# A change to a kernel

A Trainium2 kernel in raw Bass for eight cores. Each change is traced through the code before it is run; then its result is given, and at the end why.

## The inputs

From the reference program:

~~~python
kernel_name = 'mk_seq_preln_d1_jaxref_1024_ba9121'
def setup_inputs(seed: int = 0):
    np.random.seed(seed)
    _w = jnp.asarray
    def _L0_attn_setup():
        import jax, jax.numpy as jnp
        import numpy as np
        EPS = 1e-08
        def elu_feature_map(x):
            return jax.nn.elu(x) + 1.0
        key = jax.random.key(seed)
        ks = jax.random.split(key, 5)
        B, S, D = (2, 4096, 1024)
        scale = 1.0 / np.sqrt(D).astype(np.float32)
        x = jax.random.normal(ks[0], (B, S, D), dtype=jnp.float32)
        Wq = jax.random.normal(ks[1], (D, D), dtype=jnp.float32) * scale
        Wk = jax.random.normal(ks[2], (D, D), dtype=jnp.float32) * scale
        Wv = jax.random.normal(ks[3], (D, D), dtype=jnp.float32) * scale
        Wo = jax.random.normal(ks[4], (D, D), dtype=jnp.float32) * scale
        return {'x': x, 'Wq': Wq, 'Wk': Wk, 'Wv': Wv, 'Wo': Wo}
    _L0_attn_in = _L0_attn_setup()
    def _L0_ffn_setup():
        import jax, jax.numpy as jnp
        import numpy as np
        DIM, E, K, H = (1024, 8, 2, 4096)
        key = jax.random.key(seed)
        ks = jax.random.split(key, 5)
        s_in = 1.0 / np.sqrt(DIM)
        s_h = 1.0 / np.sqrt(H)
        return {'x': jax.random.normal(ks[0], (4, 2048, DIM), dtype=jnp.float32), 'Wr': jax.random.normal(ks[1], (DIM, E), dtype=jnp.float32) * s_in, 'W1': jax.random.normal(ks[2], (E, DIM, H), dtype=jnp.float32) * s_in, 'b1': jnp.zeros((E, H), dtype=jnp.float32), 'W2': jax.random.normal(ks[3], (E, H, DIM), dtype=jnp.float32) * s_h, 'b2': jnp.zeros((E, DIM), dtype=jnp.float32)}
    _L0_ffn_in = _L0_ffn_setup()
    _d = {
        "L0_attn_x": _L0_attn_in["x"],
        "L0_attn_Wq": _L0_attn_in["Wq"],
        "L0_attn_Wk": _L0_attn_in["Wk"],
        "L0_attn_Wv": _L0_attn_in["Wv"],
        "L0_attn_Wo": _L0_attn_in["Wo"],
        "L0_ffn_Wr": _L0_ffn_in["Wr"],
        "L0_ffn_W1": _L0_ffn_in["W1"],
        "L0_ffn_b1": _L0_ffn_in["b1"],
        "L0_ffn_W2": _L0_ffn_in["W2"],
        "L0_ffn_b2": _L0_ffn_in["b2"],
    }
    _x0 = _d["L0_attn_x"]
    _d["L0_attn_x"] = jax.random.normal(jax.random.fold_in(jax.random.key(seed), 1), (4, 4096, 1024), dtype=_x0.dtype)
    del _x0
    return _d
~~~

## The kernel

This version passes the check below. Parts that the changes do not touch are left out, as marked.

~~~python
import contextlib
import numpy as np
import concourse.bass as bass
import concourse.mybir as mybir
from concourse import bacc
from concourse.bass_utils import run_bass_kernel_spmd
F32 = mybir.dt.float32
BF16 = mybir.dt.bfloat16
U32 = mybir.dt.uint32
AF = mybir.ActivationFunctionType
ALU = mybir.AluOpType
AX = mybir.AxisListType
LN_EPS = 1e-5
ATTN_EPS = 1e-8
D, T, HID, E = 1024, 2048, 4096, 8
KC = D // 128
# ... lines 17 to 34 stand in the diff
    x_all = dram("x_all", [2 * NP, 128, D])
    wqkvo = dram("wqkvo", [4, KC, 128, D])
    w12 = dram("w12", [E * HC * 128, 2 * D])
    b12 = dram("b12", [E * 128, 64])
    wr_in = dram("wr_in", [128, KC, 8])
    cst_in = dram("cst_in", [128, C_ALL])
# ... lines 41 to 44 left out
    tab0 = dram("tab0", [BS, ROWW], U32)
    y = dram("y", [TR, D], F32, "ExternalOutput")
    tab = dram("tab", [TABR, ROWW], U32, "Internal")
    xn2 = dram("xn2", [TR, 2 * D], BF16, "Internal")
    es = contextlib.ExitStack()
    sbuf = lambda name, shape, dt=F32: es.enter_context(nc.sbuf_tensor(name, shape, dt))
    sem = lambda name: nc.alloc_semaphore(name=name)
    sems = lambda name, n: [nc.alloc_semaphore(name=f"{name}{i}") for i in range(n)]
    cst = sbuf("cst", [128, C_ALL])
    idf = sbuf("idf", [128, 128])
    idb = sbuf("idb", [128, 128], BF16)
    um = sbuf("um", [128, 128])
    slt = sbuf("slt", [128, 128], BF16)
    one = sbuf("one", [128, 128], BF16)
    wrhl = sbuf("wrhl", [128, KC, 16], BF16)
    bst = sbuf("bst", [128, 4, 6])
    mom = sbuf("mom", [128, 2, 12])
    lgt = sbuf("lgt", [128, 8, 8])
    rsc = sbuf("rsc", [128, 12])
    mbf = sbuf("mbf", [128, 8], BF16)
    base = sbuf("base", [128, 8])
    posu = sbuf("posu", [128, 2, 2], U32)
    trow = sbuf("trow", [128, 2, 2, ROWW], U32)
    den = sbuf("den", [128, 2, 8])
    gate = cst[:, C_GATE:C_GATE + 1]
    iop = cst[:, C_IOP:C_IOP + 1]
    aes = contextlib.ExitStack()
    asb = lambda name, shape, dt=F32: aes.enter_context(nc.sbuf_tensor(name, shape, dt))
    wkv = asb("wkv", [128, 2, 2, KC, D], BF16)
    wqo = asb("wqo", [128, 2, 2, KC, D], BF16)
    xr = asb("xr", [128, 3, D])
    xn = asb("xn", [128, D])
    xhl = asb("xhl", [128, 2, D], BF16)
    xT = asb("xT", [128, 2, KC, 128], BF16)
    qtm = asb("qtm", [128, D])
    ktm = asb("ktm", [128, D])
# ... lines 81 to 86 left out
    ahl = asb("ahl", [128, 2, D], BF16)
    aT = asb("aT", [128, 2, KC, 128], BF16)
    x2hl = asb("x2hl", [128, 2, D], BF16)
    x2T = asb("x2T", [128, 2, KC, 128], BF16)
    aes.close()
    att = qtm
    xTa = am[:, 0:8, :].rearrange("p h t -> p (h t)").bitcast(BF16).rearrange("p (a k t) -> p a k t", a=2, k=KC)
    zero = am[:, 8:16, :].rearrange("p h t -> p (h t)")
    wqo_f = wqo[:, :, :, :, :].rearrange("p a b k d -> p (a b k d)").bitcast(F32)
# ... lines 96 to 123 stand in the diff
    d_x = sems("d_x", 3)
    d_kv = sems("d_kv", 2 * KC)
    d_qo = sems("d_qo", 2)
    d_ys = sems("d_ys", 3)
    d_xn, d_zero, d_tab0 = sem("d_xn"), sem("d_zero"), sem("d_tab0")
    a_wh, v_wl = sem("a_wh"), sem("v_wl")
    v_var, a_sd, v_xn = sem("v_var"), sem("a_sd"), sem("v_xn")
    v_var2, a_sd2, v_xn2 = sem("v_var2"), sem("a_sd2"), sem("v_xn2")
    a_xh, v_xl, p_xt, a_xT, v_xT = (sem(n) for n in ("a_xh", "v_xl", "p_xt", "a_xT", "v_xT"))
    p_elu, a_exp, v_elu = sem("p_elu"), sem("a_exp"), sem("v_elu")
    p_v, a_v, v_ones = sem("p_v"), sem("a_v"), sem("v_ones")
    p_st, a_S = sem("p_st"), sem("a_S")
    p_qt, a_qT, v_qT = sem("p_qt"), sem("a_qT"), sem("v_qT")
    p_kt, a_kT, v_kT = sem("p_kt"), sem("a_kT"), sem("v_kT")
    p_sc, v_mk = sem("p_sc"), sem("v_mk")
    p_ou, v_ou = sem("p_ou"), sem("v_ou")
    a_ah, v_al, p_at, a_aT, v_aT = (sem(n) for n in ("a_ah", "v_al", "p_at", "a_aT", "v_aT"))
    p_wo, v_wo = sem("p_wo"), sem("v_wo")
    a_x2h, v_x2l, p_x2t, a_x2T, v_x2T = (sem(n) for n in ("a_x2h", "v_x2l", "p_x2t", "a_x2T", "v_x2T"))
    p_rl, v_rl, v_dif, a_e2, v_M = (sem(n) for n in ("p_rl", "v_rl", "v_dif", "a_e2", "v_M"))
    p_rk, v_rk, v_row = sem("p_rk"), sem("v_rk"), sem("v_row")
    d_sc = sems("d_sc", 2)
    v_chain, v_exp, v_map = sem("v_chain"), sem("v_exp"), sem("v_map")
    d_tb, d_bb, d_xg = sem("d_tb"), sem("d_bb"), sem("d_xg")
# ... lines 148 to 160 stand in the diff
            def proj(bank, xt, w, h, first=None):
                for k in range(KC):
                    if first is not None:
                        pe.wait_ge(a_wh, first + k + 1)
                        pe.wait_ge(v_wl, first + k + 1)
                    for a, b in ((0, 0), (0, 1), (1, 0)):
                        i = pe.matmul(pb[bank][:, :], xt[:, a, k, :], w[:, b, k, h * 512:(h + 1) * 512],
                                      start=(k == 0 and a + b == 0), stop=(k == KC - 1 and a == 1))
                return i
            def flips(bank, src):
                for k in range(KC):
                    i = pe.transpose(ph[bank][:, k * 128:(k + 1) * 128], src[:, k * 128:(k + 1) * 128], idb[:, :])
                return i
            def flips4(bank, src):
                for k in range(4):
                    i = pe.transpose(pb[bank][:, k * 128:(k + 1) * 128], src[:, k * 128:(k + 1) * 128], idf[:, :])
# ... lines 177 to 182 left out
            def state(i):
# ... lines 184 to 188 left out
                for hp in range(HP):
                    for r in range(2):
                        h = 2 * hp + r
                        m = pe.matmul(pb[hp // 4][64 * r:64 * r + 64, (hp % 4) * 65:(hp % 4) * 65 + 65],
                                      ktm[:, h * 64:(h + 1) * 64], vau[:, h, :],
                                      start=(i == 0 and hp % 4 == 0), stop=(i == 2 * NP - 1),
                                      skip_group_check=True)
# ... lines 196 to 224 left out
            def ranks():
                pe.matmul(pb[7][:, 0:8], slt[:, :], mbf[:, :], start=True, stop=True)
                pe.matmul(pb[7][:, 8:16], one[:, :], mbf[:, :], start=True, stop=True).then_inc(p_rk, 1)
# ... lines 228 to 247 left out
            for c in range(NP + 1):
                n0 = n_elu(c)
                live, prev, two = c < NP, c >= 1, c >= 2
# ... lines 251 to 324 left out
                if live:
# ... lines 326 to 344 left out
                if two:
                    pe.wait_ge(v_M, c - 1)
                    if not live:
# ... lines 348 to 356 left out
            pe.wait_ge(v_x2T, NP)
            pe.wait_ge(v_rl, NP - 1)
            logits()
            pe.wait_ge(v_M, NP)
# ... lines 361 to 373 stand in the diff
            pe.reg_mov(unit, 1)
# ... lines 375 to 457 stand in the diff
                act.activation(dst, src, AF.Copy).then_inc(a_wh, 1)
            def expo(bank, n):
                act.wait_ge(p_elu, n + 1)
                if n >= 2:
                    act.wait_ge(v_elu, n - 1)
                act.activation(et[:, n % 2, :], pb[bank][:, :], AF.Exp).then_inc(a_exp, 1)
            def v_evac(bank, n, scale):
                h = n % 2
                act.wait_ge(p_v, n + 1)
                act.activation(vau[:, 8 * h:8 * h + 8, 0:64], pb[bank][:, :].rearrange("p (h e) -> p h e", h=8),
                               AF.Copy, scale=scale).then_inc(a_v, 1)
# ... lines 469 to 471 left out
            def hi1(g):
# ... lines 473 to 475 left out
                act.activation(xhl[:, 0, :], xn[:, :], AF.Copy).then_inc(a_xh, 1)
            def xT_evac(g, bank):
# ... lines 478 to 480 left out
                act.activation(xTbuf(g)[:, 0], ph[bank].rearrange("p (k t) -> p k t", k=KC), AF.Copy).then_inc(a_xT, 1)
            def copy_state():
                for i in range(2):
                    for r in range(2):
                        rows = slice(64 * r, 64 * r + 64)
                        a = act.activation(sbd[rows, 4 * i:4 * i + 4, 65 * r:65 * r + 65],
                                           pb[i][rows, 0:260].rearrange("p (h e) -> p h e", h=4), AF.Copy)
                a.then_inc(a_S, 1)
            act.wait_ge(d_const, 96)
            act.activation(wrhl[:, :, 0:8], wrf[:, :, :], AF.Copy).then_inc(a_setup, 1)
# ... lines 491 to 512 left out
            for c in range(NP + 1):
                n0 = n_elu(c)
                live, prev, two = c < NP, c >= 1, c >= 2
# ... lines 516 to 521 left out
                if prev:
# ... lines 523 to 525 left out
                    act.activation(aT[:, 0], ph[6].rearrange("p (k t) -> p k t", k=KC), AF.Copy).then_inc(a_aT, 1)
                if live:
# ... lines 528 to 535 left out
                    act.activation(qT[:, 0:4, :], pb[6][:, :].rearrange("p (k t) -> p k t", k=4),
                                   AF.Copy).then_inc(a_qT, 1)
                    v_evac(2, 2 * NP + 2 * c, 1.0)
                    act.wait_ge(p_kt, 2 * c + 1)
                    act.activation(kT[:, 0:4, :], pb[6][:, :].rearrange("p (k t) -> p k t", k=4),
                                   AF.Copy).then_inc(a_kT, 1)
                if two:
# ... lines 543 to 545 left out
                    act.activation(x2T[:, 0], ph[4].rearrange("p (k t) -> p k t", k=KC), AF.Copy).then_inc(a_x2T, 1)
                if live:
# ... lines 548 to 553 left out
                if prev:
# ... lines 555 to 560 left out
                    act.activation(x2hl[:, 0, :], xn[:, :], AF.Copy).then_inc(a_x2h, 1)
                if live:
# ... lines 563 to 566 left out
                    act.activation(ahl[:, 0, :], att[:, :], AF.Copy).then_inc(a_ah, 1)
            act.wait_ge(p_x2t, 2 * NP - 1)
            act.activation(x2T[:, 0], ph[4].rearrange("p (k t) -> p k t", k=KC), AF.Copy).then_inc(a_x2T, 1)
            act.wait_ge(v_dif, NP)
            act.activation(rsc[:, 3:4], rsc[:, 2:3], AF.Exp).then_inc(a_e2, 1)
# ... lines 572 to 621 stand in the diff
            def landed(i):
                chain[0] += 1
                i.then_inc(v_chain, 1)
                dve.wait_ge(v_chain, chain[0])
            def norm(src, s, sv, sd, sx, n):
                m = lambda a: mom[:, s, a:a + 1]
                dve.bn_stats(bst[:, 2 * s, :], src[:, 0:512])
                landed(dve.bn_stats(bst[:, 2 * s + 1, :], src[:, 512:1024]))
# ... lines 630 to 634 left out
                for it in range(2):
                    landed(dve.tensor_scalar(m(5), m(col), m(2), m(col), ALU.mult, ALU.mult))
                    landed(dve.tensor_scalar(m(6), m(5), -0.5, 1.5, ALU.mult, ALU.add))
                    landed(dve.tensor_mul(m(7 + it), m(col), m(6)))
                    col = 7 + it
                dve.tensor_scalar(xn[:, :], src, m(0), m(col), ALU.subtract, ALU.mult).then_inc(sx, 1)
# ... lines 641 to 648 left out
            def xT_evac(g, bank):
# ... lines 650 to 652 left out
                dve.tensor_copy(xTbuf(g)[:, 1], ph[bank].rearrange("p (k t) -> p k t", k=KC)).then_inc(v_xT, 1)
            def split(dst_l, dst_h, src, n):
                dve.wait_ge(a_wh, n + 1)
                dve.tensor_sub(dst_l, src, dst_h).then_inc(v_wl, 1)
            def elu(bank, n, dst):
                dve.wait_ge(a_exp, n + 1)
                landed(dve.tensor_scalar_min(et[:, n % 2, :], et[:, n % 2, :], 1.0))
                dve.scalar_tensor_tensor(dst, pb[bank][:, :], 0.0, et[:, n % 2, :], ALU.max,
                                         ALU.add).then_inc(v_elu, 1)
            def x2_evac(c):
# ... lines 663 to 665 left out
                dve.tensor_copy(x2T[:, 1], ph[5].rearrange("p (k t) -> p k t", k=KC)).then_inc(v_x2T, 1)
# ... lines 667 to 696 left out
            def place(c):
# ... lines 698 to 701 left out
                landed(dve.tensor_add(L(4), base[:, :], pb[7][:, 0:8]))
                landed(dve.tensor_add(L(4), L(4), cst[:, C_OFF:C_OFF + 8]))
                landed(dve.tensor_add(base[:, :], base[:, :], pb[7][:, 8:16]))
# ... lines 705 to 707 left out
                dve.reduce_sum(R(8), L(5), axis=AX.X)
                landed(dve.reduce_sum(R(9), L(6), axis=AX.X))
# ... lines 710 to 715 left out
            dve.tensor_copy(idb[:, :], idf[:, :])
            dve.tensor_copy(vau[:, :, 64:65], gate.rearrange("p (a b) -> p a b", a=1).to_broadcast([128, NH, 1]))
# ... lines 718 to 723 left out
            for t in range(2 * KC):
                split(wkv[:, t // KC, 1, t % KC, :], wkv[:, t // KC, 0, t % KC, :], wqo_f[:, t * D:(t + 1) * D], t)
                if t == 3:
                    xT_evac(0, 7)
            for p in range(NP):
                norm1(p + 1)
                if p >= 1:
                    dve.wait_ge(p_st, p)
                elu(2, 2 * p, ktm[:, 0:512])
                lo1(p + 1)
# ... lines 734 to 740 stand in the diff
                live, prev, two = c < NP, c >= 1, c >= 2
                if live:
                    if prev:
                        dve.wait_ge(a_ah, c)
# ... lines 745 to 749 left out
                if prev:
# ... lines 751 to 753 left out
                    dve.tensor_copy(aT[:, 1], ph[7].rearrange("p (k t) -> p k t", k=KC)).then_inc(v_aT, 1)
                if live:
# ... lines 756 to 765 left out
                    dve.tensor_copy(qT[:, 4:8, :], pb[7][:, :].rearrange("p (k t) -> p k t", k=4)).then_inc(v_qT, 1)
                    dve.wait_ge(p_kt, 2 * c + 2)
                    dve.tensor_copy(kT[:, 4:8, :], pb[7][:, :].rearrange("p (k t) -> p k t", k=4)).then_inc(v_kT, 1)
# ... lines 769 to 771 left out
                def add_wo(h):
                    s = (NP + c - 1) % 3
                    cols = slice(h * 512, (h + 1) * 512)
                    dve.wait_ge(p_wo, 2 * (c - 1) + h + 1)
                    dve.tensor_add(xr[:, s, cols], xr[:, s, cols], pb[4 + h][:, :]).then_inc(v_wo, 1)
                def masks(pair):
                    dve.wait_ge(p_sc, 2 * c + pair + 1)
                    for r in range(2):
                        dve.tensor_mul(am[:, 8 * pair + r:8 * pair + 8:2, :],
                                       pb[6 + r][:, :].rearrange("p (h t) -> p h t", h=4),
                                       um[:, :].rearrange("p (o t) -> p o t", o=1).to_broadcast([128, 4, 128])
# ... lines 783 to 785 left out
                if live:
# ... lines 787 to 789 left out
                if live:
# ... lines 791 to 798 left out
                if live:
                    for i, hps in enumerate(((0, 1, 2), (3, 4, 5), (6, 7))):
                        n = 2 * len(hps)
                        o = pb[4 + i][:, 0:65 * n].rearrange("p (h e) -> p h e", h=n)
# ... lines 803 to 805 left out
                        dve.tensor_mul(att[:, hps[0] * 128:(hps[-1] + 1) * 128].rearrange("p (h e) -> p h e", h=n),
                                       o[:, :, 0:64],
                                       den[:, 1, 0:n].rearrange("p (h e) -> p h e", e=1).to_broadcast([128, n, 64])
# ... lines 809 to 814 left out
            top2(NP - 1)
            place(NP - 1)
            kk = lambda a, n: cst[:, a:a + n]
            row8 = lambda ap: ap.rearrange("p (e k) -> p e k", e=1).to_broadcast([128, 8, 8])
# ... lines 819 to 825 stand in the diff
                                      nbe[:, 7:8, 0:8].to_broadcast([128, NB, 8])))
                landed(dve.reduce_sum(B(dst), mpw[:, :, :], axis=AX.X))
                landed(dve.tensor_scalar_add(B(dst), B(dst), nbe[:, vec, 0:1]))
            dve.wait_ge(a_S, NP)
            for i in range(2):
                dve.memset(pb[i][:, :], 0.0)
# ... lines 832 to 834 left out
            landed(dve.tensor_tensor(mpe[:, :, :], col8(V(0)), row8(kk(C_K256, 8)), ALU.is_gt))
            landed(dve.reduce_sum(V(1), mpe[:, :, :], axis=AX.X))
            landed(dve.reduce_sum(nbe[:, 7, 0:1], V(1), axis=AX.X))
            landed(dve.tensor_scalar(nbe[:, 7, 1:2], nbe[:, 7, 0:1], -1.0, float(NB), ALU.mult, ALU.add))
# ... lines 839 to 841 left out
            landed(dve.scalar_tensor_tensor(V(4), kk(C_REV, 8), 2.0 ** -12, V(4), ALU.mult, ALU.add))
            landed(dve.tensor_tensor(mpe[:, :, :], row8(V(4)), col8(V(4)), ALU.is_gt))
            landed(dve.reduce_sum(V(5), mpe[:, :, :], axis=AX.X))
            landed(dve.scalar_tensor_tensor(V(1), V(5), nbe[:, 7, 1:2], V(1), ALU.is_lt, ALU.add))
# ... lines 846 to 851 left out
            landed(dve.tensor_mul(mpe[:, :, :], row8(V(1)), kk(C_LINC, 64).rearrange("p (e k) -> p e k", e=8)))
            landed(dve.reduce_sum(V(6), mpe[:, :, :], axis=AX.X))
            landed(dve.tensor_tensor(mp8[:, :, :], nbe[:, 6:7, 0:8].to_broadcast([128, NB, 8]),
                                     kk(C_BIO, NB).rearrange("p (b e) -> p b e", e=1).to_broadcast([128, NB, 8]),
                                     ALU.is_le))
            landed(dve.reduce_sum(B(0), mp8[:, :, :], axis=AX.X))
            landed(dve.tensor_mul(mpw[:, :, :], mp8[:, :, :], nbe[:, 1:2, 0:8].to_broadcast([128, NB, 8])))
            landed(dve.reduce_sum(B(1), mpw[:, :, :], axis=AX.X))
            landed(dve.tensor_scalar(B(4), B(0), float(HC * 128), iop, ALU.mult, ALU.add))
            landed(dve.tensor_tensor(wix[:, :, :], B(4).rearrange("p (b m) -> p b m", m=1).to_broadcast([128, NB, HC]),
                                     kk(C_M128, HC).rearrange("p (b m) -> p b m", b=1).to_broadcast([128, NB, HC]), ALU.add))
            landed(dve.tensor_scalar(bix[:, :], B(0), 128.0, iop, ALU.mult, ALU.add))
# ... lines 864 to 866 left out
            landed(dve.tensor_sub(B(1), kk(C_BIO, NB), B(1)))
            landed(dve.tensor_mul(B(1), B(1), B(2)))
            landed(dve.tensor_sub(B(3), B(3), B(1)))
            landed(dve.tensor_tensor(B(3), B(3), B(2), ALU.min))
            landed(dve.tensor_scalar_max(B(5), B(3), 1.0))
# ... lines 872 to 928 stand in the diff
            gp.wait_ge(d_tab0, 16)
            for c in range(NP):
                gp.wait_ge(v_row, c + 1)
                for s in range(2):
# ... lines 933 to 967 stand in the diff
            gp.wait_ge(v_map, 1)
            for par in range(2):
# ... lines 970 to 992 stand in the diff
                             (one[:, :], one_in), (wrf[:, :, :], wr_in)):
                sp.dma_start(out=dst, in_=src).then_inc(d_const, 16)
            def load_x(g):
                sp.dma_start(out=xr[:, g % 3, :], in_=x_all[g]).then_inc(d_x[g % 3], 16)
            load_x(0)
            for t in range(2 * KC):
                sp.dma_start(out=wqo_f[:, t * D:(t + 1) * D], in_=wqkvo[1 + t // KC, t % KC]).then_inc(d_kv[t], 16)
# ... lines 1000 to 1006 stand in the diff
                if p >= 2:
                    sp.wait_ge(a_wh, 2 * KC + p - 1)
                    sp.wait_ge(v_wl, 2 * KC + p - 1)
                sp.dma_start(out=stq[p % 2], in_=wqkvo[3 * (p // KC), p % KC]).then_inc(d_qo[p % 2], 16)
# ... lines 1011 to 1013 left out
            for c in range(NP + 1):
                if c >= 1:
# ... lines 1016 to 1020 left out
                    sp.dma_start(out=xn2[(c - 1) * 128:c * 128, :],
# ... lines 1022 to 1032 left out
def _stage_inputs(inputs, core):
    x = np.ascontiguousarray(np.asarray(inputs["L0_attn_x"], dtype=np.float32))
    b, half = core // 2, core % 2
    own = x[b, half * T:(half + 1) * T]
    pre = x[b, 0:T] if half == 1 else own
    cst = np.zeros((128, C_ALL), np.float32)
    cst[:, C_K256:C_K256 + 8] = np.arange(8) * float(BS)
    cst[:, C_LINC:C_LINC + 64] = np.tril(np.ones((8, 8))).reshape(-1)
    cst[:, C_BIO:C_BIO + NB] = np.arange(NB)
    cst[:, C_REV:C_REV + 8] = 8 - np.arange(8)
    cst[:, C_OFF:C_OFF + 8] = np.arange(8) * EROWS
    cst[:, C_TOK:C_TOK + NP] = np.arange(NP)[None, :] * 128 + np.arange(128)[:, None]
# ... lines 1045 to 1051 stand in the diff
    }
def _stage_weights(inputs):
    import ml_dtypes
# ... lines 1055 to 1062 stand in the diff
    tab0 = np.zeros((BS, ROWW), np.uint32)
# ... lines 1064 to 1070 stand in the diff
        "id_in": np.eye(128, dtype=np.float32),
        "slt_in": np.tril(np.ones((128, 128), np.float32), -1).T.astype(bfl),
        "one_in": np.ones((128, 128), bfl),
        "tab0": tab0,
    }
def kernel(**inputs):
# ... lines 1077 to 1085 left out
    out = np.empty((4, 4096, D), np.float32)
    for core in range(n_cores):
        b, half = core // 2, core % 2
        out[b, half * T:(half + 1) * T] = np.asarray(res.results[core]["y"])[0:T]
    return out
~~~

## The check

Each version is built for the chip and then run in the instruction-level simulator with its race detector on. The run must end, and the outputs must be finite and agree with the reference within bounds. A version can fail by a data race, a semaphore race, a deadlock, NaN or inf, wrong values, a read of memory that it has not written, or a refusal by the build. The simulator fills memory that was never written with NaN and refuses most reads of bytes that still belong to an earlier tile. The race detector takes semaphore waits and drains, with what follows from them, as order. Queue order serves between TensorE's matmuls and transposes, except in the row-tile case below; on another engine it does not order a compute instruction's write after an earlier compute instruction's read, whatever the distance. It also counts as data races, when nothing orders them, two engines on one PSUM bank and 32-partition quadrant, reads included; two matmuls from different row tiles of one tiling mode into one bank and quadrant; and two Pool instructions in which different Q7 cores both read or both write the same 16 partitions, the cores being counted from each operand's start partition. A wait on an engine's compute instruction covers its earlier compute instructions. Most reads of SBUF or PSUM bytes last written under another tensor's name are refused, padding included.

## Change 1, to the kernel above

~~~diff
--- before.py
+++ after.py
@@ -17,18 +17,21 @@
 HC = HID // 128
 NH, HP = 16, 8
 NP = T // 128
-NB = T * 2 // 256 + E - 1
-BS = 256
+BS = 512
+NB = (T * 2 - E) // BS + E
+NG = BS // 128
+NU = 32
 EROWS = T
 TABR = E * EROWS + BS
 ROWW = 16
 TR = T + BS
-NQ = NB * HC
-NSTG, NSPL, NHB = 4, 5, 4
+NQ = NB * NU
+NSTG, NSPL = 5, 4
 C_K256, C_LINC, C_BIO, C_REV, C_OFF, C_TOK, C_IOP, C_GATE, C_M128, C_SLOT = (
     0, 8, 72, 72 + NB, 80 + NB, 88 + NB, 104 + NB, 105 + NB, 106 + NB, 106 + NB + HC)
-C_ALL = C_SLOT + 2
+C_ALL = C_SLOT + NG
 MAGIC = 12582912.0
+HBANK = (0, 1, 7)
 def build_program():
     nc = bacc.Bacc("TRN2", target_bir_lowering=False)
     dram = lambda name, shape, dt=F32, kind="ExternalInput": nc.dram_tensor(name, shape, dt, kind=kind).ap()
@@ -96,28 +99,28 @@
     wrf = x2T[:, 0, 0, :].bitcast(F32).rearrange("p (k e) -> p k e", k=KC)
     stq = [x2hl[:, :, :].rearrange("p a d -> p (a d)").bitcast(F32),
            x2T[:, :, :, :].rearrange("p a k t -> p (a k t)").bitcast(F32)]
-    stg = sbuf("stg", [128, NSTG, 2 * D])
-    wh = sbuf("wh", [128, NSPL, 2 * D], BF16)
-    wl = sbuf("wl", [128, NSPL, 2 * D], BF16)
-    xg = sbuf("xg", [128, 2, 2 * D], BF16)
-    xgT = sbuf("xgT", [128, 2, 2, KC, BS], BF16)
-    hst = sbuf("hst", [128, 2, BS])
-    hh = sbuf("hh", [128, NHB, BS], BF16)
-    hl = sbuf("hl", [128, NHB, BS], BF16)
-    yT = sbuf("yT", [128, KC, BS])
-    ysb = sbuf("ysb", [128, 2, D])
-    tb = sbuf("tb", [128, 2, 2, ROWW], U32)
+    tb = sbuf("tb", [128, 2, NG, ROWW], U32)
     bb = sbuf("bb", [128, 2, 64])
     mp8 = sbuf("mp8", [128, NB, 8])
     mpw = sbuf("mpw", [128, NB, 8])
     mpe = sbuf("mpe", [128, 8, 8])
     nbe = sbuf("nbe", [128, 8, 9])
     mpb = sbuf("mpb", [128, 8, NB])
-    mph = sbuf("mph", [128, 4, NB, 2])
+    mph = sbuf("mph", [128, 4, NB, NG])
     cnt = sbuf("cnt", [128, NB], U32)
-    tix = sbuf("tix", [128, NB, 2], U32)
-    wix = sbuf("wix", [128, NB, HC], U32)
+    tix = sbuf("tix", [128, NB, NG], U32)
+    wix = sbuf("wix", [128, NB, NU], U32)
     bix = sbuf("bix", [128, NB], U32)
+    stg = sbuf("stg", [128, NSTG, 2 * D])
+    wh = sbuf("wh", [128, NSPL, 2 * D], BF16)
+    wl = sbuf("wl", [128, NSPL, 2 * D], BF16)
+    xg = sbuf("xg", [128, NG, 2 * D], BF16)
+    xgT = sbuf("xgT", [128, 2, KC, BS], BF16)
+    hst = sbuf("hst", [128, 2, BS])
+    hh = sbuf("hh", [128, HC, BS], BF16)
+    hl = sbuf("hl", [128, HC, BS], BF16)
+    yT = sbuf("yT", [128, 2, BS])
+    ysb = sbuf("ysb", [128, NG, D])
     pb = [es.enter_context(nc.psum_tensor(f"pb{i}", [128, 512], F32)) for i in range(8)]
     ph = [p[:, :].bitcast(BF16) for p in pb]
     d_const, v_setup, a_setup = sem("d_const"), sem("v_setup"), sem("a_setup")
@@ -148,13 +151,18 @@
     d_ws = sems("d_ws", NSTG)
     a_fh, v_fl = sem("a_fh"), sem("v_fl")
     p_xg, a_xg, v_xg = sem("p_xg"), sem("a_xg"), sem("v_xg")
-    p_h, a_g, v_h = sem("p_h"), sem("a_g"), sem("v_h")
-    p_w2, p_y, a_yT, v_yT = sem("p_w2"), sem("p_y"), sem("a_yT"), sem("v_yT")
-    p_yt, a_ys, v_ys = sem("p_yt"), sem("a_ys"), sem("v_ys")
+    p_h, a_g, a_hh, v_hl = sem("p_h"), sem("a_g"), sem("a_hh"), sem("v_hl")
+    p_u, a_yT, p_yt, v_ys = sem("p_u"), sem("a_yT"), sem("p_yt"), sem("v_ys")
     d_out = sem("d_out")
     def xTbuf(g):
         return xTa if g < NP and g % 2 else xT[:, :, :, :]
     n_elu = lambda c: 2 * NP + 4 * c
+    def unit_done(eng, q):
+        b, u = divmod(q, NU)
+        if u < NU // 2:
+            eng.wait_ge(p_h, b * HC + 2 * u + 2)
+        else:
+            eng.wait_ge(p_u, b * NU // 2 + u - NU // 2 + 1)
     with nc.Block() as block:
         @block.tensor
         def _(pe):
@@ -361,13 +369,13 @@
             pe.wait_ge(v_rk, NP - 1)
             ranks()
             def gather_flips(b, j):
-                n = 4 * b + j
-                half, part = divmod(j, 2)
+                n = 2 * NG * b + j
+                g, part = divmod(j, 2)
                 if n >= 2:
                     (pe.wait_ge(a_xg, n // 2) if part == 0 else pe.wait_ge(v_xg, n // 2))
                 for k in range(KC):
-                    i = pe.transpose(ph[6 + part][:, k * 128:(k + 1) * 128],
-                                     xg[:, half, part * D + k * 128:part * D + (k + 1) * 128], idb[:, :])
+                    i = pe.transpose(ph[4 + part][:, k * 128:(k + 1) * 128],
+                                     xg[:, g, part * D + k * 128:part * D + (k + 1) * 128], idb[:, :])
                 i.then_inc(p_xg, 1)
             unit, cols_n = pe.alloc_register("unit"), [pe.alloc_register(f"cols_n{i}") for i in range(2)]
             shp = [pe.shape_register(i) for i in range(2)]
@@ -375,83 +383,75 @@
             def extent(b):
                 pe.reg_load(cols_n[b % 2], cnt[0:1, b:b + 1])
                 pe.move_shape([shp[b % 2]], [[(unit, cols_n[b % 2]), (unit, unit), (unit, unit), (unit, unit)]])
-            def first(q):
-                b, m = divmod(q, HC)
-                if m == 0:
-                    extent(b)
-                live = shp[b % 2]
+            def split_ready(q):
                 pe.wait_ge(a_fh, q + 1)
                 pe.wait_ge(v_fl, q + 1)
-                if m == 0:
-                    pe.wait_ge(a_xg, 2 * b + 2)
-                    pe.wait_ge(v_xg, 2 * b + 2)
-                if q >= 2:
-                    pe.wait_ge(a_g, q - 1)
-                s = q % NSPL
+            def first(q, i):
+                b, u = divmod(q, NU)
+                n = b * HC + 2 * u + i
+                s, live = q % NSPL, shp[b % 2]
+                if n >= 3:
+                    pe.wait_ge(a_hh, n - 2)
                 for k in range(KC):
-                    cols = slice(k * 128, (k + 1) * 128)
+                    cols = slice(i * D + k * 128, i * D + (k + 1) * 128)
                     for w, a in ((wh, 0), (wh, 1), (wl, 0)):
-                        i = pe.matmul(pb[4 + q % 2][:, 0:BS].shape_from_register(live), w[:, s, cols],
-                                      xgT[:, b % 2, a, k, :].shape_from_register(live),
-                                      start=(k == 0 and w is wh and a == 0), stop=(k == KC - 1 and w is wl))
-                i.then_inc(p_h, 1)
+                        mm = pe.matmul(pb[HBANK[n % 3]][:, :].shape_from_register(live), w[:, s, cols],
+                                       xgT[:, a, k, :].shape_from_register(live),
+                                       start=(k == 0 and w is wh and a == 0), stop=(k == KC - 1 and w is wl))
+                return mm
             def second(q):
-                b, m = divmod(q, HC)
-                pe.wait_ge(v_h, q + 1)
-                if m == 0 and b:
-                    pe.wait_ge(a_yT, 4 * b)
-                    pe.wait_ge(v_yT, 4 * b)
-                s = q % NSPL
-                live = shp[b % 2]
-                for j in range(KC):
-                    cols = slice(D + j * 128, D + (j + 1) * 128)
+                b, u = divmod(q, NU)
+                j, half = divmod(u - NU // 2, 2)
+                n = KC * b + j
+                s, live = q % NSPL, shp[b % 2]
+                pe.wait_ge(a_hh, b * HC + 16 * half + 16)
+                pe.wait_ge(v_hl, b * HC + 16 * half + 16)
+                if half == 0 and n >= 2:
+                    pe.wait_ge(a_yT, n - 1)
+                for i in range(16):
+                    cols = slice(i * 128, (i + 1) * 128)
                     for w, src in ((wh, hh), (wh, hl), (wl, hh)):
-                        i = pe.matmul(pb[j // 2][:, (j % 2) * BS:(j % 2 + 1) * BS].shape_from_register(live), w[:, s, cols],
-                                      src[:, q % NHB, :].shape_from_register(live),
-                                      start=(m == 0 and j % 2 == 0 and w is wh and src is hh),
-                                      stop=(m == HC - 1 and w is wl), skip_group_check=True)
-                    if m == HC - 1 and j % 2 == 1 and j < KC - 1:
-                        i.then_inc(p_y, 1)
-                i.then_inc(p_w2, 1)
+                        mm = pe.matmul(pb[2 + j % 2][:, :].shape_from_register(live), w[:, s, cols],
+                                       src[:, 16 * half + i, :].shape_from_register(live),
+                                       start=(half == 0 and i == 0 and w is wh and src is hh),
+                                       stop=(half == 1 and i == 15 and w is wl))
+                mm.then_inc(p_u, 1)
             def y_flips(b, j):
-                n = 4 * b + j
-                half, part = divmod(j, 2)
-                pe.wait_ge(a_yT, 4 * b + 4)
-                pe.wait_ge(v_yT, 4 * b + 4)
-                if n >= 2:
-                    (pe.wait_ge(a_ys, n // 2) if part == 0 else pe.wait_ge(v_ys, n // 2))
-                for k in range(4):
-                    i = pe.transpose(pb[6 + part][:, k * 128:(k + 1) * 128],
-                                     yT[:, 4 * part + k, half * 128:(half + 1) * 128], idf[:, :])
+                n = KC * b + j
+                pe.wait_ge(a_yT, n + 1)
+                if n >= 1:
+                    pe.wait_ge(v_ys, n)
+                for g in range(NG):
+                    i = pe.transpose(pb[6][:, g * 128:(g + 1) * 128], yT[:, j % 2, g * 128:(g + 1) * 128], idf[:, :])
                 i.then_inc(p_yt, 1)
             pe.wait_ge(v_map, 1)
-            pe.wait_ge(d_xg, 32)
-            for j in range(4):
-                gather_flips(0, j)
+            for g in range(NG):
+                pe.wait_ge(d_xg, 16 * (g + 1))
+                gather_flips(0, 2 * g)
+                gather_flips(0, 2 * g + 1)
             for b in range(NB):
-                q = b * HC
-                for m in range(HC):
-                    first(q + m)
-                    if m == 0 and b:
-                        second(q - 1)
-                    if m >= 2:
-                        second(q + m - 2)
-                    if b and 4 <= m < 8:
-                        if m == 4 and b == 1:
-                            pe.wait_ge(a_xg, 2)
-                            pe.wait_ge(v_xg, 2)
-                        y_flips(b - 1, m - 4)
-                    if b + 1 < NB and 16 <= m < 20:
-                        if m == 16:
-                            pe.wait_ge(d_xg, 32 * (b + 2))
-                            if b:
-                                pe.wait_ge(a_ys, 2 * b)
-                                pe.wait_ge(v_ys, 2 * b)
-                        gather_flips(b + 1, m - 16)
-                second(q + HC - 2)
-            second(NQ - 1)
-            for j in range(4):
-                y_flips(NB - 1, j)
+                extent(b)
+                for u in range(NU):
+                    q = b * NU + u
+                    split_ready(q)
+                    if u < NU // 2:
+                        if u == 0:
+                            pe.wait_ge(a_xg, NG * (b + 1))
+                            pe.wait_ge(v_xg, NG * (b + 1))
+                        for i in range(2):
+                            mm = first(q, i)
+                            mm.then_inc(p_h, 1)
+                    else:
+                        second(q)
+                    if b and u == 1:
+                        y_flips(b - 1, KC - 1)
+                    if u >= 18 and u % 2 == 0:
+                        y_flips(b, (u - 18) // 2)
+                    if b + 1 < NB and 20 <= u < 20 + 2 * NG:
+                        if u % 2 == 0:
+                            pe.wait_ge(d_xg, 16 * (NG * (b + 1) + (u - 20) // 2 + 1))
+                        gather_flips(b + 1, u - 20)
+            y_flips(NB - 1, KC - 1)
         @block.scalar
         def _(act):
             def split(dst, src):
@@ -572,50 +572,50 @@
             def hi(q):
                 act.wait_ge(d_ws[q % NSTG], 16 * (q // NSTG + 1))
                 if q >= NSPL:
-                    act.wait_ge(p_w2, q - NSPL + 1)
+                    unit_done(act, q - NSPL)
                 act.activation(wh[:, q % NSPL, :], stg[:, q % NSTG, :], AF.Copy).then_inc(a_fh, 1)
-            def xg_evac(b, half):
-                act.wait_ge(p_xg, 4 * b + 2 * half + 1)
-                act.activation(xgT[:, b % 2, 0, :, half * 128:(half + 1) * 128],
-                               ph[6].rearrange("p (k t) -> p k t", k=KC), AF.Copy).then_inc(a_xg, 1)
-            def y_evac(b):
-                for j in range(4):
-                    if j == 0:
-                        act.wait_ge(p_y, 3 * b + 1)
-                    if j == 2:
-                        act.wait_ge(p_y, 3 * b + 2)
-                    act.activation(yT[:, j, :], pb[j // 2][:, (j % 2) * BS:(j % 2 + 1) * BS], AF.Identity,
-                                   bias=bb[:, b % 2, 32 + j:33 + j]).then_inc(a_yT, 1)
-            def ys(b, half):
-                act.wait_ge(p_yt, 4 * b + 2 * half + 1)
-                if b:
-                    act.wait_ge(d_out, 32 * b)
-                act.activation(ysb[:, half, 0:512], pb[6][:, :], AF.Copy,
-                               scale=tb[:, b % 2, half, 1:2].bitcast(F32)).then_inc(a_ys, 1)
+            def xg_evac(b, g):
+                act.wait_ge(p_xg, 2 * (NG * b + g) + 1)
+                act.activation(xgT[:, 0, :, g * 128:(g + 1) * 128],
+                               ph[4].rearrange("p (k t) -> p k t", k=KC), AF.Copy).then_inc(a_xg, 1)
+            def gelu(b, m):
+                n = b * HC + m
+                act.wait_ge(p_h, n + 1)
+                if n >= 2:
+                    act.wait_ge(v_hl, n - 1)
+                act.activation(hst[:, n % 2, :], pb[HBANK[n % 3]][:, :], AF.Gelu,
+                               bias=bb[:, b % 2, m:m + 1]).then_inc(a_g, 1)
+                if m == 0 and b:
+                    unit_done(act, b * NU - 1)
+                act.activation(hh[:, m, :], pb[HBANK[n % 3]][:, :], AF.Gelu,
+                               bias=bb[:, b % 2, m:m + 1]).then_inc(a_hh, 1)
+            def y_evac(b, j):
+                n = KC * b + j
+                unit_done(act, b * NU + 17 + 2 * j)
+                if n >= 2:
+                    act.wait_ge(p_yt, n - 1)
+                act.activation(yT[:, j % 2, :], pb[2 + j % 2][:, :], AF.Identity,
+                               bias=bb[:, b % 2, 32 + j:33 + j]).then_inc(a_yT, 1)
             hi(0)
             hi(1)
-            for half in range(2):
-                xg_evac(0, half)
+            for g in range(NG):
+                xg_evac(0, g)
             for q in range(NQ):
-                b, m = divmod(q, HC)
+                b, u = divmod(q, NU)
                 if q + 2 < NQ:
                     hi(q + 2)
-                if m == 0:
+                if u == 0:
                     act.wait_ge(d_bb, 16 * (b + 1))
-                act.wait_ge(p_h, q + 1)
-                if q >= 2:
-                    act.wait_ge(v_h, q - 1)
-                act.activation(hst[:, q % 2, :], pb[4 + q % 2][:, 0:BS], AF.Gelu,
-                               bias=bb[:, b % 2, m:m + 1]).then_inc(a_g, 1)
-                if b and m == 0:
-                    y_evac(b - 1)
-                if b and m in (5, 7):
-                    ys(b - 1, (m - 5) // 2)
-                if b + 1 < NB and m in (17, 19):
-                    xg_evac(b + 1, (m - 17) // 2)
-            y_evac(NB - 1)
-            ys(NB - 1, 0)
-            ys(NB - 1, 1)
+                    if b:
+                        y_evac(b - 1, KC - 1)
+                if u < NU // 2:
+                    gelu(b, 2 * u)
+                    gelu(b, 2 * u + 1)
+                if u >= 18 and u % 2 == 0:
+                    y_evac(b, (u - 18) // 2)
+                if b + 1 < NB and 21 <= u < 21 + 2 * NG and u % 2:
+                    xg_evac(b + 1, (u - 21) // 2)
+            y_evac(NB - 1, KC - 1)
         @block.vector
         def _(dve):
             chain = [0]
@@ -734,7 +734,7 @@
                 elu(3, 2 * p + 1, ktm[:, 512:1024])
                 split(wqo[:, p // KC, 1, p % KC, :], wqo[:, p // KC, 0, p % KC, :], stq[p % 2], 2 * KC + p)
                 if p == 0:
-                    dve.wait_ge(d_zero, 64)
+                    dve.wait_ge(d_zero, 32 * NG)
                 xT_evac(p + 1, 7)
             for c in range(NP + 1):
                 n0 = n_elu(c)
@@ -819,7 +819,7 @@
             col8 = lambda ap: ap.rearrange("p (e k) -> p e k", k=1).to_broadcast([128, 8, 8])
             V = lambda i: nbe[:, i, 0:8]
             B = lambda i: mpb[:, i, :]
-            halves = lambda ap: ap.rearrange("p (b h) -> p b h", h=1).to_broadcast([128, NB, 2])
+            groups = lambda ap: ap.rearrange("p (b h) -> p b h", h=1).to_broadcast([128, NB, NG])
             def per_block(dst, vec):
                 landed(dve.tensor_sub(V(7), nbe[:, vec, 1:9], nbe[:, vec, 0:8]))
                 landed(dve.tensor_mul(mpw[:, :, :], mp8[:, :, :],
@@ -872,57 +872,49 @@
             landed(dve.tensor_copy(cnt[:, :], B(5)))
             landed(dve.scalar_tensor_tensor(B(4), B(0), float(EROWS), B(1), ALU.mult, ALU.add))
             landed(dve.tensor_scalar_add(B(4), B(4), -float(E * EROWS)))
-            slot = kk(C_SLOT, 2).rearrange("p (b h) -> p b h", b=1).to_broadcast([128, NB, 2])
-            landed(dve.tensor_tensor(mph[:, 0, :, :], halves(B(3)), slot, ALU.is_gt))
-            landed(dve.tensor_mul(mph[:, 1, :, :], mph[:, 0, :, :], halves(B(4))))
+            slot = kk(C_SLOT, NG).rearrange("p (b h) -> p b h", b=1).to_broadcast([128, NB, NG])
+            landed(dve.tensor_tensor(mph[:, 0, :, :], groups(B(3)), slot, ALU.is_gt))
+            landed(dve.tensor_mul(mph[:, 1, :, :], mph[:, 0, :, :], groups(B(4))))
             landed(dve.tensor_add(mph[:, 2, :, :], mph[:, 1, :, :], slot))
             landed(dve.tensor_scalar_add(tix[:, :, :], mph[:, 2, :, :], float(E * EROWS)))
             dve.sem_inc(v_map, 1)
             def lo(q):
                 dve.wait_ge(a_fh, q + 1)
                 if q >= NSPL:
-                    dve.wait_ge(p_w2, q - NSPL + 1)
+                    unit_done(dve, q - NSPL)
                 dve.tensor_sub(wl[:, q % NSPL, :], stg[:, q % NSTG, :], wh[:, q % NSPL, :]).then_inc(v_fl, 1)
-            def xg_evac(b, half):
-                dve.wait_ge(p_xg, 4 * b + 2 * half + 2)
-                dve.tensor_copy(xgT[:, b % 2, 1, :, half * 128:(half + 1) * 128],
-                                ph[7].rearrange("p (k t) -> p k t", k=KC)).then_inc(v_xg, 1)
-            def y_evac(b):
-                for j in range(4, KC):
-                    if j == 4:
-                        dve.wait_ge(p_y, 3 * b + 3)
-                    if j == 6:
-                        dve.wait_ge(p_w2, HC * (b + 1))
-                    dve.tensor_scalar(yT[:, j, :], pb[j // 2][:, (j % 2) * BS:(j % 2 + 1) * BS],
-                                      bb[:, b % 2, 32 + j:33 + j], None, ALU.add).then_inc(v_yT, 1)
-            def ys(b, half):
-                dve.wait_ge(p_yt, 4 * b + 2 * half + 2)
-                if b:
-                    dve.wait_ge(d_out, 32 * b)
-                dve.tensor_scalar(ysb[:, half, 512:1024], pb[7][:, :], tb[:, b % 2, half, 1:2].bitcast(F32), None,
-                                  ALU.mult).then_inc(v_ys, 1)
+            def xg_evac(b, g):
+                dve.wait_ge(p_xg, 2 * (NG * b + g) + 2)
+                dve.tensor_copy(xgT[:, 1, :, g * 128:(g + 1) * 128],
+                                ph[5].rearrange("p (k t) -> p k t", k=KC)).then_inc(v_xg, 1)
+            def h_lo(b, m):
+                n = b * HC + m
+                dve.wait_ge(a_hh, n + 1)
+                dve.tensor_sub(hl[:, m, :], hst[:, n % 2, :], hh[:, m, :]).then_inc(v_hl, 1)
+            def ys(b, j):
+                dve.wait_ge(p_yt, KC * b + j + 1)
+                if b and j == 0:
+                    dve.wait_ge(d_out, 16 * NG * b)
+                dve.tensor_mul(ysb[:, :, j * 128:(j + 1) * 128], pb[6][:, :].rearrange("p (g d) -> p g d", g=NG),
+                               tb[:, b % 2, :, 1:2].bitcast(F32).to_broadcast([128, NG, 128])).then_inc(v_ys, 1)
             lo(0)
             lo(1)
-            for half in range(2):
-                xg_evac(0, half)
+            for g in range(NG):
+                xg_evac(0, g)
             for q in range(NQ):
-                b, m = divmod(q, HC)
+                b, u = divmod(q, NU)
                 if q + 2 < NQ:
                     lo(q + 2)
-                dve.wait_ge(a_g, q + 1)
-                if q >= NHB:
-                    dve.wait_ge(p_w2, q - NHB + 1)
-                landed(dve.tensor_copy(hh[:, q % NHB, :], hst[:, q % 2, :]))
-                dve.tensor_sub(hl[:, q % NHB, :], hst[:, q % 2, :], hh[:, q % NHB, :]).then_inc(v_h, 1)
-                if b and m == 0:
-                    y_evac(b - 1)
-                if b and m in (5, 7):
-                    ys(b - 1, (m - 5) // 2)
-                if b + 1 < NB and m in (17, 19):
-                    xg_evac(b + 1, (m - 17) // 2)
-            y_evac(NB - 1)
-            ys(NB - 1, 0)
-            ys(NB - 1, 1)
+                if u < NU // 2:
+                    h_lo(b, 2 * u)
+                    h_lo(b, 2 * u + 1)
+                if b and u == 2:
+                    ys(b - 1, KC - 1)
+                if u >= 19 and u % 2:
+                    ys(b, (u - 19) // 2)
+                if b + 1 < NB and 22 <= u < 22 + 2 * NG and u % 2 == 0:
+                    xg_evac(b + 1, (u - 22) // 2)
+            ys(NB - 1, KC - 1)
         @block.gpsimd
         def _(gp):
             gp.dma_start(out=tab[E * EROWS:TABR, :], in_=tab0).then_inc(d_tab0, 16)
@@ -933,35 +925,34 @@
                     gp.indirect_dma_start(tab, bass.IndirectOffsetOnAxis(ap=posu[:, c % 2, s:s + 1], axis=0),
                                           trow[:, c % 2, s, :], None).then_inc(d_sc[c % 2], 16)
             def table(b):
-                for half in range(2):
-                    gp.indirect_dma_start(tb[:, b % 2, half, :], None, tab,
-                                          bass.IndirectOffsetOnAxis(ap=tix[:, b, half:half + 1], axis=0)
+                for g in range(NG):
+                    gp.indirect_dma_start(tb[:, b % 2, g, :], None, tab,
+                                          bass.IndirectOffsetOnAxis(ap=tix[:, b, g:g + 1], axis=0)
                                           ).then_inc(d_tb, 16)
                 gp.indirect_dma_start(bb[:, b % 2, :], None, b12,
                                       bass.IndirectOffsetOnAxis(ap=bix[:, b:b + 1], axis=0)).then_inc(d_bb, 16)
             def tokens(b):
-                gp.wait_ge(d_tb, 32 * (b + 1))
+                gp.wait_ge(d_tb, 16 * NG * (b + 1))
                 if b:
-                    gp.wait_ge(p_xg, 4 * b)
-                for half in range(2):
-                    gp.indirect_dma_start(xg[:, half, :], None, xn2,
-                                          bass.IndirectOffsetOnAxis(ap=tb[:, b % 2, half, 0:1], axis=0)
+                    gp.wait_ge(p_xg, 2 * NG * b)
+                for g in range(NG):
+                    gp.indirect_dma_start(xg[:, g, :], None, xn2,
+                                          bass.IndirectOffsetOnAxis(ap=tb[:, b % 2, g, 0:1], axis=0)
                                           ).then_inc(d_xg, 16)
             def weights(q):
                 if q >= NSTG:
                     gp.wait_ge(a_fh, q - NSTG + 1)
                     gp.wait_ge(v_fl, q - NSTG + 1)
                 gp.indirect_dma_start(stg[:, q % NSTG, :], None, w12,
-                                      bass.IndirectOffsetOnAxis(ap=wix[:, q // HC, q % HC:q % HC + 1], axis=0)
+                                      bass.IndirectOffsetOnAxis(ap=wix[:, q // NU, q % NU:q % NU + 1], axis=0)
                                       ).then_inc(d_ws[q % NSTG], 16)
             def results(b):
-                gp.wait_ge(a_ys, 2 * b + 2)
-                gp.wait_ge(v_ys, 2 * b + 2)
+                gp.wait_ge(v_ys, KC * (b + 1))
                 if b:
-                    gp.wait_ge(d_out, 32 * b)
-                for half in range(2):
-                    gp.indirect_dma_start(y, bass.IndirectOffsetOnAxis(ap=tb[:, b % 2, half, 0:1], axis=0),
-                                          ysb[:, half, :], None, compute_op=ALU.add).then_inc(d_out, 16)
+                    gp.wait_ge(d_out, 16 * NG * b)
+                for g in range(NG):
+                    gp.indirect_dma_start(y, bass.IndirectOffsetOnAxis(ap=tb[:, b % 2, g, 0:1], axis=0),
+                                          ysb[:, g, :], None, compute_op=ALU.add).then_inc(d_out, 16)
             gp.wait_ge(v_exp, 1)
             for q in range(NSTG):
                 weights(q)
@@ -970,23 +961,23 @@
                 gp.wait_ge(d_sc[par], 16 * NP)
             table(0)
             gp.wait_ge(d_xn, 16 * NP)
-            gp.wait_ge(d_zero, 64)
+            gp.wait_ge(d_zero, 32 * NG)
             tokens(0)
             for s in range(3):
                 gp.wait_ge(d_ys[s], 16 * len(range((s - NP) % 3, NP, 3)))
             for q in range(NSTG, NQ):
-                b, m = divmod(q, HC)
+                b, u = divmod(q, NU)
                 weights(q)
-                if b and m == 12:
+                if b and u == 8:
                     results(b - 1)
-                if b + 1 < NB and m == 14:
+                if b + 1 < NB and u == 10:
                     if b:
-                        gp.wait_ge(d_out, 32 * b)
+                        gp.wait_ge(d_out, 16 * NG * b)
                     table(b + 1)
-                if b + 1 < NB and m == 16:
+                if b + 1 < NB and u == 12:
                     tokens(b + 1)
             results(NB - 1)
-            gp.wait_ge(d_out, 32 * NB)
+            gp.wait_ge(d_out, 16 * NG * NB)
         @block.sync
         def _(sp):
             for dst, src in ((cst[:, :], cst_in), (idf[:, :], id_in), (um[:, :], um_in), (slt[:, :], slt_in),
@@ -1000,7 +991,7 @@
                 if t in (7, 11):
                     load_x((t - 3) // 4)
             sp.wait_ge(v_setup, 1)
-            for i in range(2):
+            for i in range(NG):
                 sp.dma_start(out=xn2[T + 128 * i:T + 128 * (i + 1), :], in_=zero.bitcast(BF16)).then_inc(d_zero, 16)
                 sp.dma_start(out=y[T + 128 * i:T + 128 * (i + 1), :], in_=zero).then_inc(d_zero, 16)
             for p in range(NP):
@@ -1045,7 +1036,7 @@
     cst[:, C_IOP] = np.arange(128)
     cst[:, C_GATE] = half
     cst[:, C_M128:C_M128 + HC] = np.arange(HC) * 128
-    cst[:, C_SLOT:C_SLOT + 2] = np.arange(128)[:, None] + np.array([0, 128])
+    cst[:, C_SLOT:C_SLOT + NG] = np.arange(128)[:, None] + 128 * np.arange(NG)
     return {
         "x_all": np.ascontiguousarray(np.concatenate([pre, own]).reshape(2 * NP, 128, D)),
         "cst_in": cst,
@@ -1055,8 +1046,8 @@
     bfl = np.dtype(ml_dtypes.bfloat16)
     f32 = lambda n: np.asarray(inputs[n], dtype=np.float32)
     wqkvo = np.stack([f32(f"L0_attn_W{n}").T.reshape(KC, 128, D) for n in "qkvo"])
-    W1 = f32("L0_ffn_W1").reshape(E, KC, 128, HC, 128).transpose(0, 3, 2, 1, 4).reshape(E, HC, 128, D)
-    W2 = f32("L0_ffn_W2").reshape(E, HC, 128, D)
+    W1 = f32("L0_ffn_W1").reshape(E, KC, 128, 16, 2, 128).transpose(0, 3, 2, 4, 1, 5).reshape(E, 16, 128, 2 * D)
+    W2 = f32("L0_ffn_W2").reshape(E, 2, 16, 128, KC, 128).transpose(0, 4, 1, 3, 2, 5).reshape(E, 16, 128, 2 * D)
     b12 = np.zeros((E, 128, 64), np.float32)
     b12[:, :, 0:HC] = f32("L0_ffn_b1").reshape(E, HC, 128).transpose(0, 2, 1)
     b12[:, :, 32:32 + KC] = f32("L0_ffn_b2").reshape(E, KC, 128).transpose(0, 2, 1)
@@ -1064,7 +1055,7 @@
     tab0[:, 0] = T + np.arange(BS)
     return {
         "wqkvo": np.ascontiguousarray(wqkvo),
-        "w12": np.concatenate([W1, W2], axis=3).reshape(E * HC * 128, 2 * D),
+        "w12": np.concatenate([W1, W2], axis=1).reshape(E * NU * 128, 2 * D),
         "b12": b12.reshape(E * 128, 64),
         "wr_in": np.ascontiguousarray(f32("L0_ffn_Wr").reshape(KC, 128, 8).transpose(1, 0, 2)),
         "um_in": np.triu(np.ones((128, 128), np.float32)),
~~~

### Trace

1. The diff in order.
   - Constants: BS 256→512, NB 23→15 by `(T * 2 - E) // BS + E` (4088//512 = 7, plus 8), NG 4, NU 32, NSTG 5, NSPL 4, HBANK (0, 1, 7).
   - SBUF: small tables move ahead of `stg`; `xgT` loses its double buffer; `hh`, `hl` hold a whole block; `yT` has two slots.
   - Semaphores: `a_hh`, `v_hl`, `p_u` replace `v_h`, `p_w2`, `p_y`; `unit_done` is new.
   - PE: flips on banks 4/5, h on 0/1/7, y on 2/3, y flips on 6.
   - ACT, DVE: `gelu`, `y_evac`, `h_lo`, `ys`.
   - Pool: four gathers or scatters per block on `d_tb`, `d_xg`, `d_out`.
   - Sync: eight zero stores. Host: new w12 layout.

2. Does it fit? Persistent tensors: 628 (cst, C_ALL = 157) + 512 + 256 + 512 + 256 + 256 + 256 + 96 + 96 + 256 + 48 + 16 + 32 + 16 + 256 + 64 = 3556 B. FFN tables `tb` to `bix`: 6248 B. Then 40960 + 16384 + 16384 + 16384 + 16384 + 4096 + 32768 + 32768 + 4096 + 16384 = 196608. The sum is 206412 B, against about 212992 usable. The FFN phase fits with some 6 KiB left.

3. The phases alias. Is `hh` written while stores still read `xr`? From the end of the persistent area `wkv` and `wqo` fill 0–131071, and `xr` is 131072–143359. `hh` starts at about 116840, so m = 13 reaches the edge and later m fall inside `xr`. gelu(0, 13) belongs to unit 6, whose `hi(6)` waits `d_ws` for a load issued in `for q in range(NSTG, NQ)`, after the Pool waits on every `d_ys`. Stores from `x2hl` are covered by `gp.wait_ge(d_xn, 16 * NP)` ahead of `tokens(0)`, on which every first() depends through `d_xg`. Ordered, provided that wait on `d_xg` means what it says; step 9 looks at it.

4. Host layout. W1 ends as E, unit, p, i, k, c, so column `i * D + k * 128` is hidden block 2u+i. W2 ends as E, j, half, p, i, c; unit 16+2j+half, matching `divmod(u - NU // 2, 2)`. `wix` is built with HC = NU = 32. Values agree.

5. Block map. Blocks per expert are counted against k*512, at most 15 in all. Dead slots read row `slot + E * EROWS`, and `tab0` has 512 rows; `xn2` and `y` have T+512 rows, zeroed by 4+4 DMAs, 128 increments, matching `32 * NG`. Lines 846–851 are left out; nothing is judged on them.

6. h path. First n waits `a_hh >= n - 2`, so the bank's earlier user n-3 is drained: n = 3 returns to bank 0 after a_hh 1. `hst` slot n%2 is reused after `v_hl >= n - 1`. At m = 0 of block b ACT waits `unit_done(act, b * NU - 1)`, p_u >= 16b, before overwriting `hh`; `hl` follows through `a_hh`. Full 512-column ACT reads with fewer live columns meet older finite data: banks 0/1 are memset, bank 7 was filled whole by attention's transposes and, in its first 16 columns, by `ranks`. Only live columns feed the second matmuls.

7. y path. j = 0 writes bank 2, j = 1 bank 3, j = 2 waits a_yT n-1. `y_evac` waits unit 17+2j, the second half. `y_flips` n waits `a_yT` n+1 and `v_ys` n; `yT` slot reuse waits p_yt n-1. For block 1, PE u = 1 flips n = 7 and waits v_ys 7, issued by DVE at u = 31 of block 0. No cycle: DVE there waits only unit u = 29 and `hi`. `ys` has one PSUM input and one SBUF input, legal for VectorE.

8. xgT, single buffered: ACT's evac for b+1 waits a flip issued at u = 20, after all firsts of block b on PE. The Trainium skill's TensorE page has matmuls completing in program order, so this is safe. Flip j = 2 at u = 22 waits a_xg 4(b+1)+1, from ACT at u = 21: no deadlock. Pool's `results` at u = 8 needs v_ys from DVE u = 2, also reached.

9. Gathers into `xg`. `tokens(0)` issues four indirect DMAs back to back, each `.then_inc(d_xg, 16)`, with no wait among them. PE formerly waited 32, the total of both gathers. Now it runs
   `pe.wait_ge(d_xg, 16 * (g + 1))` and then flips group g. Does 16 mean that gather 0 has landed? Each gather's increment arrives as sixteen +1s from separate SDMA engines. With four in flight, 16 can be made of, say, ten from gather 0 and six from gathers 1–3. The Trainium skill's DMA page states exactly this: two DMAs in flight sharing one semaphore let an intermediate wait pass before the earlier one has landed, and the same queue gives no completion order. Nothing else makes PE wait for gather 0: `v_map` precedes its issue.

10. For later blocks, at u = 20, 22, 24, 26 the waits are 16*(4(b+1)+1) to 16*(4(b+1)+4). For b = 0: 80, 96, 112, 128. Of these only 128 is a total. Weight loads that the Pool issues after them use other semaphores.

11. Other shared DMA semaphores are waited on at totals: `d_tb` at 64(b+1), with the next table issued later; `d_out` at 64b; `d_zero` at 128. `d_ws` has one per slot, and slot reuse waits `a_fh`. `d_bb` has one DMA per block: table(b+1) follows `weights` at u = 10, whose a_fh wait implies ACT passed its `d_bb` wait at u = 0. These close.

12. Weighing. The layout, capacity, bank rotation and handshakes hold. The partial waits on `d_xg` in the FFN prologue do not: increments from four unordered gathers can satisfy each, on every schedule as the code is written. The first encounter is `pe.wait_ge(d_xg, 16)` in the FFN prologue. The consequence would be an unordered read of `xg`, but the wait itself is the ambiguous thing, so a semaphore race is forecast ahead of a data race. What leaves room for a pass is a detector that takes one Pool queue's gathers as completing in order.

Verdict before the run: it fails with a semaphore race (chance of passing: 22 in 100).

### Result

The version failed with a semaphore race.

~~~text
SemaphoreRace: PE (I-8263) waits for semaphore $188 d_xg >= 16, which can be met by Pool (I-46643) (incremented it to 16) and also by Pool (I-46652) (incremented it to 64): on hardware the wait may pass after either.
~~~

## Trying a fix

Step 9 found this fault. The message's PE wait `$188 d_xg >= 16` is the g = 0 wait; Pool (I-46643) and (I-46652), which reach 16 and 64, fit the first and last gathers of `tokens(0)`. The repair is one semaphore per group, which keeps the flips by group.

~~~diff
--- before.py
+++ after.py
@@ -148,5 +148,5 @@
     d_sc = sems("d_sc", 2)
     v_chain, v_exp, v_map = sem("v_chain"), sem("v_exp"), sem("v_map")
-    d_tb, d_bb, d_xg = sem("d_tb"), sem("d_bb"), sem("d_xg")
+    d_tb, d_bb, d_xg = sem("d_tb"), sem("d_bb"), sems("d_xg", NG)
     d_ws = sems("d_ws", NSTG)
     a_fh, v_fl = sem("a_fh"), sem("v_fl")
@@ -427,5 +427,5 @@
             pe.wait_ge(v_map, 1)
             for g in range(NG):
-                pe.wait_ge(d_xg, 16 * (g + 1))
+                pe.wait_ge(d_xg[g], 16)
                 gather_flips(0, 2 * g)
                 gather_flips(0, 2 * g + 1)
@@ -450,5 +450,5 @@
                     if b + 1 < NB and 20 <= u < 20 + 2 * NG:
                         if u % 2 == 0:
-                            pe.wait_ge(d_xg, 16 * (NG * (b + 1) + (u - 20) // 2 + 1))
+                            pe.wait_ge(d_xg[(u - 20) // 2], 16 * (b + 2))
                         gather_flips(b + 1, u - 20)
             y_flips(NB - 1, KC - 1)
@@ -939,5 +939,5 @@
                     gp.indirect_dma_start(xg[:, g, :], None, xn2,
                                           bass.IndirectOffsetOnAxis(ap=tb[:, b % 2, g, 0:1], axis=0)
-                                          ).then_inc(d_xg, 16)
+                                          ).then_inc(d_xg[g], 16)
             def weights(q):
                 if q >= NSTG:
~~~

Each `d_xg[g]` gains 16 per block, and `tokens(b)` first waits `p_xg >= 2 * NG * b`, so the next 16 comes only after PE has passed its wait for the last. Every target is then a total. Three more semaphores, with `d_xg` at 188 and few declared after it, stay under 256. The remaining risk is a second fault behind the first: a block count in a left-out line, or a handshake that the run had not reached. Chance of passing: 85 in 100.

The patched version passed the check.

The pass confirms the cure: each `d_xg[g]` has one gather in flight, and every PE wait on it is for a total. The order is what the split waits need, no more, and the flips by group stay. The price is three more semaphores. No fault hidden behind the first showed, including in the left-out lines that the forecast feared. The printed lines show no second place to mend. The patched version was not run on a chip.

## Why change 1 failed

The rule is the one on the Trainium skill's DMA page: when DMAs in flight share a semaphore, only the full total says that any given one has landed, and one queue gives no completion order. The old kernel also put two gathers on one `d_xg`, but its waits of 32 and `32 * (b + 2)` were totals. By that page a chip could let PE transpose stale `xg` bytes (not run).

The trace in hindsight. The forecast was right, and step 9 decided it. Step 10's 80, 96, 112 and 128 recount correctly.

Step 7 is false in "DVE there waits only unit u = 29 and `hi`". At u = 31 of block 0, `ys(0, 6)` also runs `dve.wait_ge(p_yt, KC * b + j + 1)`, which is 7. The increment comes from `y_flips(0, 6)` at PE's u = 30, so its no-cycle finding still holds.

Step 3 is too wide in "later m fall inside `xr`". By its own offsets m = 14 to 24 do, m = 25 (142440–143463) crosses the end of `xr` at 143359, and m = 26 to 31 lie beyond it. Its ordering of the writes that do reach `xr` is not changed by that.

The result settles step 12's doubt: the detector does not take one Pool queue's gathers as completing in order. The condition that step 3 left open is met in the patched version, whose waits on `d_xg[g]` mean what they say. Step 5 left lines 846–851 unjudged; the patched version passed with them as they are.

To carry over. When a change splits a wait on several DMAs into per-DMA waits, check that each threshold is the full total of everything that can have been issued on that semaphore by then. Otherwise give each DMA in flight its own semaphore, or issue the next one only after the wait for the one before.
